# Two-layer equivariant graph network with residual layer norms: the whole hand-synchronised kernel and its host layout

A Trainium2 kernel in raw Bass, reviewed for correctness before it was run.

## The reference

~~~python
import numpy as np
import jax
import jax.numpy as jnp
def _softmax(x, axis=-1):
    return jax.nn.softmax(x, axis=axis)
def _gelu(x):
    return jax.nn.gelu(x, approximate=True)
def _silu(x):
    return jax.nn.silu(x)
def _sigmoid(x):
    return jax.nn.sigmoid(x)
def _layernorm(x, axis=-1, eps=1e-05):
    m = jnp.mean(x, axis=axis, keepdims=True)
    v = jnp.var(x, axis=axis, keepdims=True)
    return (x - m) / jnp.sqrt(v + eps)
def _scatter_add(tgt, idx, src, axis=0):
    return tgt.at[idx].add(src)
def _segment_sum(src, seg, n):
    return jax.ops.segment_sum(src, seg, n)
kernel_name = 'mk_gnn_resnorm_d2_gnn_r8_59f576'
def setup_inputs(seed: int=0):
    np.random.seed(seed)
    _w = jnp.asarray
    def _rec_inputs():
        import jax
        import jax.numpy as jnp
        _gk = jax.random.key(seed)
        x = -1.686e-05 + 1 * jax.random.normal(jax.random.fold_in(_gk, 1), (6250, 160), jnp.float32)
        _s = jax.random.randint(jax.random.fold_in(_gk, 2), (50000,), 0, 6250, jnp.int32)
        _d = jax.random.randint(jax.random.fold_in(_gk, 3), (50000,), 0, 6250, jnp.int32)
        _loop = jnp.arange(6250, dtype=jnp.int32)
        src = jnp.concatenate([_s, _d, _loop])
        dst = jnp.concatenate([_d, _s, _loop])
        _o = jnp.argsort(dst, stable=True)
        src = src[_o]
        dst = dst[_o]
        edge_attr_16 = -0.000191324 + 0.999809 * jax.random.normal(jax.random.fold_in(_gk, 12), (106250, 16), jnp.float32)
        edge_attr_4 = -0.000107899 + 1.00008 * jax.random.normal(jax.random.fold_in(_gk, 13), (106250, 4), jnp.float32)
        node_vec1 = jax.random.uniform(jax.random.fold_in(_gk, 15), (6250, 1), jnp.float32, 0.0, 1)
        return (x, src, dst, edge_attr_16, edge_attr_4, node_vec1)
    x, src, dst, edge_attr_16, edge_attr_4, node_vec1 = _rec_inputs()
    def _L0_gnn_setup():
        import jax, jax.numpy as jnp
        import numpy as np
        N, E = (6250, 100000)
        MUL0, MUL1 = (64, 32)
        D = MUL0 + 3 * MUL1
        INV3 = float(1.0 / np.sqrt(3.0))
        INV6 = float(1.0 / np.sqrt(6.0))
        C0 = float(1.0 / np.sqrt(MUL0 + MUL1))
        C1 = float(np.sqrt(3.0 / (MUL0 + 2 * MUL1)))
        LIN_S = float(1.0 / np.sqrt(MUL0))
        LIN_V = float(1.0 / np.sqrt(MUL1))
        key = jax.random.key(seed)
        ks = jax.random.split(key, 10)
        x = jax.random.normal(ks[0], (N, D), dtype=jnp.float32)
        sh = jax.random.normal(ks[1], (E, 4), dtype=jnp.float32)
        edge_index = jax.random.randint(ks[2], (2, E), 0, N, dtype=jnp.int64)
        W1 = jax.random.normal(ks[3], (MUL0, MUL0), dtype=jnp.float32)
        W2 = jax.random.normal(ks[4], (MUL1, MUL0), dtype=jnp.float32)
        W3 = jax.random.normal(ks[5], (MUL0, MUL1), dtype=jnp.float32)
        W4 = jax.random.normal(ks[6], (MUL1, MUL1), dtype=jnp.float32)
        W5 = jax.random.normal(ks[7], (MUL1, MUL1), dtype=jnp.float32)
        Ws = jax.random.normal(ks[8], (MUL0, MUL0), dtype=jnp.float32)
        Wv = jax.random.normal(ks[9], (MUL1, MUL1), dtype=jnp.float32)
        return {'x': x, 'sh': sh, 'W1': W1, 'W2': W2, 'W3': W3, 'W4': W4, 'W5': W5, 'Ws': Ws, 'Wv': Wv, 'edge_index': edge_index}
    _L0_gnn_all = _L0_gnn_setup()
    _L0_gnn_in = {k: v for k, v in _L0_gnn_all.items() if k in ('W1', 'W2', 'W3', 'W4', 'W5', 'Ws', 'Wv')}
    del _L0_gnn_all
    def _L1_gnn_setup():
        import jax, jax.numpy as jnp
        import numpy as np
        N = 2500
        E = 40000
        MUL0 = 64
        MUL1 = 32
        FC_IN = 16
        FC_H = 64
        WNUM = 192
        key = jax.random.key(seed)
        ks = jax.random.split(key, 16)
        return {'x': jax.random.normal(ks[0], (N, MUL0 + 3 * MUL1), jnp.float32), 'node_attr': jnp.ones((N, 1), jnp.float32), 'edge_scalars': jax.random.normal(ks[1], (E, FC_IN), jnp.float32), 'edge_attr_sh': jax.random.normal(ks[2], (E, 4), jnp.float32), 'edge_src': jax.random.randint(ks[3], (E,), 0, N), 'edge_dst': jax.random.randint(ks[4], (E,), 0, N), 'Wfc1': jax.random.normal(ks[5], (FC_IN, FC_H), jnp.float32), 'Wfc2': jax.random.normal(ks[6], (FC_H, WNUM), jnp.float32), 'Wsc0': jax.random.normal(ks[7], (MUL0, MUL0), jnp.float32), 'Wsc1': jax.random.normal(ks[8], (MUL1, MUL1), jnp.float32), 'Wl1_0': jax.random.normal(ks[9], (MUL0, MUL0), jnp.float32), 'Wl1_1': jax.random.normal(ks[10], (MUL1, MUL1), jnp.float32), 'Wl2_s': jax.random.normal(ks[11], (MUL0 + MUL1, MUL0), jnp.float32), 'Wl2_v': jax.random.normal(ks[12], (MUL0 + MUL1, MUL1), jnp.float32), 'Wa': 0.1 * jax.random.normal(ks[13], (MUL0 + MUL1, 1), jnp.float32)}
    _L1_gnn_all = _L1_gnn_setup()
    _L1_gnn_in = {k: v for k, v in _L1_gnn_all.items() if k in ('Wfc1', 'Wfc2', 'Wsc0', 'Wsc1', 'Wl1_0', 'Wl1_1', 'Wl2_s', 'Wl2_v', 'Wa')}
    del _L1_gnn_all
    return {'x': x, 'src': src, 'dst': dst, 'edge_attr_16': edge_attr_16, 'edge_attr_4': edge_attr_4, 'node_vec1': node_vec1, 'L0_gnn_W1': _L0_gnn_in['W1'], 'L0_gnn_W2': _L0_gnn_in['W2'], 'L0_gnn_W3': _L0_gnn_in['W3'], 'L0_gnn_W4': _L0_gnn_in['W4'], 'L0_gnn_W5': _L0_gnn_in['W5'], 'L0_gnn_Ws': _L0_gnn_in['Ws'], 'L0_gnn_Wv': _L0_gnn_in['Wv'], 'L1_gnn_Wfc1': _L1_gnn_in['Wfc1'], 'L1_gnn_Wfc2': _L1_gnn_in['Wfc2'], 'L1_gnn_Wsc0': _L1_gnn_in['Wsc0'], 'L1_gnn_Wsc1': _L1_gnn_in['Wsc1'], 'L1_gnn_Wl1_0': _L1_gnn_in['Wl1_0'], 'L1_gnn_Wl1_1': _L1_gnn_in['Wl1_1'], 'L1_gnn_Wl2_s': _L1_gnn_in['Wl2_s'], 'L1_gnn_Wl2_v': _L1_gnn_in['Wl2_v'], 'L1_gnn_Wa': _L1_gnn_in['Wa']}
def reference(x, src, dst, edge_attr_16, edge_attr_4, node_vec1, L0_gnn_W1, L0_gnn_W2, L0_gnn_W3, L0_gnn_W4, L0_gnn_W5, L0_gnn_Ws, L0_gnn_Wv, L1_gnn_Wfc1, L1_gnn_Wfc2, L1_gnn_Wsc0, L1_gnn_Wsc1, L1_gnn_Wl1_0, L1_gnn_Wl1_1, L1_gnn_Wl2_s, L1_gnn_Wl2_v, L1_gnn_Wa):
    import jax
    import jax.numpy as jnp
    def _L0_gnn_ref(x, sh, W1, W2, W3, W4, W5, Ws, Wv, edge_index):
        import jax, jax.numpy as jnp
        import numpy as np
        N, E = (6250, 100000)
        MUL0, MUL1 = (64, 32)
        D = MUL0 + 3 * MUL1
        INV3 = float(1.0 / np.sqrt(3.0))
        INV6 = float(1.0 / np.sqrt(6.0))
        C0 = float(1.0 / np.sqrt(MUL0 + MUL1))
        C1 = float(np.sqrt(3.0 / (MUL0 + 2 * MUL1)))
        LIN_S = float(1.0 / np.sqrt(MUL0))
        LIN_V = float(1.0 / np.sqrt(MUL1))
        n = x.shape[0]
        src, dst = (edge_index[0], edge_index[1])
        s = x[:, :MUL0]
        v = x[:, MUL0:].reshape(n, MUL1, 3)
        ss, vv = (s[src], v[src])
        e0 = sh[:, 0:1]
        e1 = sh[:, 1:4]
        dot = jnp.einsum('eui,ei->eu', vv, e1)
        out0 = C0 * (ss * e0 @ W1 + dot * INV3 @ W2)
        p3 = (ss @ W3)[:, :, None] * e1[:, None, :] * INV3
        p4 = jnp.einsum('eui,uw->ewi', vv * e0[:, :, None], W4) * INV3
        p5 = jnp.einsum('eui,uw->ewi', jnp.cross(vv, e1[:, None, :]), W5) * INV6
        out1 = C1 * (p3 + p4 + p5)
        m = jnp.concatenate([out0, out1.reshape(-1, 3 * MUL1)], axis=1)
        m_agg = jax.ops.segment_sum(m, dst, num_segments=n)
        hs = m_agg[:, :MUL0] @ Ws * LIN_S
        hv = jnp.einsum('nui,uw->nwi', m_agg[:, MUL0:].reshape(n, MUL1, 3), Wv) * LIN_V
        h = jnp.concatenate([hs, hv.reshape(n, 3 * MUL1)], axis=1)
        return x + jax.nn.relu(h)
    def _L1_gnn_ref(x, node_attr, edge_scalars, edge_attr_sh, edge_src, edge_dst, Wfc1, Wfc2, Wsc0, Wsc1, Wl1_0, Wl1_1, Wl2_s, Wl2_v, Wa):
        import jax, jax.numpy as jnp
        import numpy as np
        N = 2500
        E = 40000
        MUL0 = 64
        MUL1 = 32
        FC_IN = 16
        FC_H = 64
        WNUM = 192
        n = x.shape[0]
        x0 = x[:, :MUL0]
        x1 = x[:, MUL0:].reshape(n, MUL1, 3)
        a = node_attr
        h = jax.nn.silu(edge_scalars @ (Wfc1 / jnp.sqrt(jnp.float32(FC_IN))))
        w = h @ (Wfc2 / jnp.sqrt(jnp.float32(FC_H)))
        w0 = w[:, :64]
        w1 = w[:, 64:128]
        w2 = w[:, 128:160]
        w3 = w[:, 160:192]
        inv8 = 1.0 / jnp.sqrt(jnp.float32(MUL0))
        inv32 = 1.0 / jnp.sqrt(jnp.float32(MUL1))
        sc = jnp.concatenate([x0 @ Wsc0 * a * inv8, (jnp.einsum('num,uv->nvm', x1, Wsc1) * a[..., None] * inv32).reshape(n, 3 * MUL1)], axis=1)
        f0 = x0 @ Wl1_0 * a * inv8
        f1 = jnp.einsum('num,uv->nvm', x1, Wl1_1) * a[..., None] * inv32
        e0 = f0[edge_src]
        e1 = f1[edge_src]
        sh0 = edge_attr_sh[:, :1]
        sh1 = edge_attr_sh[:, 1:4]
        mid0 = w0 * e0 * sh0
        mid1 = w3 * jnp.einsum('eum,em->eu', e1, sh1) / jnp.sqrt(3.0)
        mid2 = w1[:, :, None] * e0[:, :, None] * sh1[:, None, :]
        mid3 = w2[:, :, None] * e1 * sh0[:, :, None]
        cnt = jnp.clip(jax.ops.segment_sum(jnp.ones(edge_dst.shape, x.dtype), edge_dst, num_segments=n), 1.0)
        def smean(v):
            s = jax.ops.segment_sum(v, edge_dst, num_segments=n)
            return s / cnt.reshape((n,) + (1,) * (v.ndim - 1))
        n0, n1 = (smean(mid0), smean(mid1))
        n2, n3 = (smean(mid2), smean(mid3))
        scal = jnp.concatenate([n0, n1], axis=1)
        vec = jnp.concatenate([n2, n3], axis=1)
        inv96 = 1.0 / jnp.sqrt(jnp.float32(MUL0 + MUL1))
        alpha = scal @ Wa * a * inv96
        out_s = scal @ Wl2_s * a * inv96
        out_v = jnp.einsum('num,uv->nvm', vec, Wl2_v) * a[..., None] * inv96
        conv = jnp.concatenate([out_s, out_v.reshape(n, 3 * MUL1)], axis=1)
        return sc + alpha * conv
    edge_index = jnp.stack([src, dst])
    x = _layernorm(x + _L0_gnn_ref(x, edge_attr_4, L0_gnn_W1, L0_gnn_W2, L0_gnn_W3, L0_gnn_W4, L0_gnn_W5, L0_gnn_Ws, L0_gnn_Wv, edge_index), axis=-1)
    x = _layernorm(x + _L1_gnn_ref(x, node_vec1, edge_attr_16, edge_attr_4, src, dst, L1_gnn_Wfc1, L1_gnn_Wfc2, L1_gnn_Wsc0, L1_gnn_Wsc1, L1_gnn_Wl1_0, L1_gnn_Wl1_1, L1_gnn_Wl2_s, L1_gnn_Wl2_v, L1_gnn_Wa), axis=-1)
    return x
_drawn_inputs = setup_inputs
def setup_inputs(seed=0):
    import zlib
    import numpy as np
    out = dict(_drawn_inputs(seed))
    spreads = {}
    factors = {'edge_attr_16': 8.0,
     'L1_gnn_Wfc1': 8.0,
     'L1_gnn_Wfc2': 8.0,
     'L1_gnn_Wl1_0': 8.0,
     'L1_gnn_Wl1_1': 8.0,
     'L1_gnn_Wl2_s': 8.0,
     'L1_gnn_Wl2_v': 8.0,
     'L1_gnn_Wa': 8.0}
    for name, (base, spread) in spreads.items():
        noise = np.random.default_rng([zlib.crc32(name.encode()), seed]).standard_normal(out[name].shape)
        drawn = base * np.exp(spread * noise) if base else spread * noise
        out[name] = jnp.asarray(drawn.astype(out[name].dtype))
    for name, factor in factors.items():
        out[name] = (out[name] * factor).astype(out[name].dtype)
    return out
~~~

## The kernel

A first version; none has passed the check yet.

The kernel runs both message-passing layers over destination-sorted edges in 278 groups of 384. Source rows are gathered by indirect DMA. A matmul with a masked one-hot matrix sums each group into a 32-node window, which is then transposed and added into a resident SBUF accumulator. Dense weights are applied per node tile after aggregation, with layer norm and residual fused there. Rings of two and four buffers, each with its own semaphore, let loads, gathers and the engines overlap, and a runtime pass loop covers groups that span more than 32 nodes.

~~~python
from contextlib import ExitStack
import concourse.bass as bass
import numpy as np
from concourse import mybir
F32 = mybir.dt.float32
BF16 = mybir.dt.bfloat16
I32 = mybir.dt.int32
ALU = mybir.AluOpType
ACT = mybir.ActivationFunctionType
AX = mybir.AxisListType
NODES, EDGES, D = 6250, 106250, 160
MUL0, MUL1 = 64, 32
FC_IN, FC_H, WNUM = 16, 64, 192
EPS = 1e-5
BLOCK = 128
GB = 3
W = 32
UB = 2 * GB
UNITS = -(-EDGES // (BLOCK * UB))
GROUPS = 2 * UNITS
BLOCKS = UB * UNITS
ROUNDS = (UNITS - 1) // 2
assert UNITS == 1 + 2 * ROUNDS
TILES = -(-NODES // 128)
NPAD = TILES * 128
SUMS_W = NPAD + W
FG = D // 32
SLOTS = 4
NO_NODE = 1 << 20
FAR = float(1 << 21)
C0 = float(1.0 / np.sqrt(MUL0 + MUL1))
C1 = float(np.sqrt(3.0 / (MUL0 + 2 * MUL1)))
INV3 = float(1.0 / np.sqrt(3.0))
INV6 = float(1.0 / np.sqrt(6.0))
LIN_S = float(1.0 / np.sqrt(MUL0))
LIN_V = float(1.0 / np.sqrt(MUL1))
INV96 = float(1.0 / np.sqrt(MUL0 + MUL1))
ONE = slice(0, 1)
class Slots:
    def __init__(self, sems, first):
        self.sems, self.first = sems, first
    def at(self, i, c):
        n = len(self.sems)
        i, c = i + c // n, c % n
        return self.sems[c], i + 1 + (c >= self.first)
    def exists(self, i, c):
        n = len(self.sems)
        return not isinstance(i, int) or i * n + c >= self.first - n
def wait(eng, slots, i, c, each=1):
    if slots.exists(i, c):
        sem, count = slots.at(i, c)
        eng.wait_ge(sem, count * each)
def gnn_kernel(nc, xp, src_u, dst_t, sh_t, es_u, node_a, L0s, L0v, L0scale, Ws, Wv,
               Wfc1, Wfc2, WnA, WnB, Wc1, iota_w, ident_d, out):
    nodes_x = nc.dram_tensor("nodes_x", [NPAD, D], F32, kind="Internal").ap()
    nodes_f = nc.dram_tensor("nodes_f", [NPAD, D], F32, kind="Internal").ap()
    ctx = ExitStack()
    with ctx:
        def sb(name, shape, dt=F32, scope=ctx):
            return scope.enter_context(nc.sbuf_tensor(name, shape, dt))
        def sem(name):
            return ctx.enter_context(nc.semaphore(name))
        sums = sb("sums", [128, FG, SUMS_W])
        dst_f = sb("dst_f", [128, BLOCKS])
        sh = sb("sh", [128, BLOCKS, 4])
        local = sb("local", [128, BLOCKS])
        far = sb("far", [128, BLOCKS])
        bases = sb("bases", [128, GROUPS])
        next_base = sb("next_base", [1, 1])
        base_i = sb("base_i", [1, GROUPS + 2], I32)
        iota = sb("iota", [128, W])
        ident = sb("ident", [128, 128])
        ones_b = sb("ones_b", [128, 1], BF16)
        ones_r = sb("ones_r", [1, 128])
        eps = sb("eps", [128, 1])
        a_t = sb("a_t", [128, TILES])
        wc0 = sb("wc0", [128, FG, D])
        wfc1 = sb("wfc1", [2 * FC_IN, 2 * FC_H])
        wfc2 = sb("wfc2", [128, WNUM])
        wnA = sb("wnA", [128, 2 * D])
        wnB = sb("wnB", [32, 2 * D])
        wc1 = sb("wc1", [128, FG, D + 1])
        gain = sb("gain", [128, TILES])
        small = sb("small", [128, 8])
        passes = sb("passes", [1, 4], I32)
        ps = ctx.enter_context(nc.psum_tensor("ps", [128, 8, 512], F32))
        def slots(name, n=SLOTS, first=2):
            return Slots([sem(f"{name}{c}") for c in range(n)], first)
        idx_loaded = slots("idx_loaded", 2, 1)
        es_loaded = slots("es_loaded", 2, 1)
        hit_done = slots("hit_done")
        M_done = slots("M_done")
        P_done = slots("P_done")
        h_done = slots("h_done", 2, 1)
        silu_done = slots("silu_done", 2, 1)
        w_done = slots("w_done")
        agg_done = slots("agg_done")
        T_done = slots("T_done")
        TT_done = slots("TT_done")
        sum_done = slots("sum_done")
        cnt_done = slots("cnt_done")
        edge_slots = [idx_loaded, es_loaded, hit_done, M_done, P_done, h_done, silu_done,
                      w_done, agg_done, T_done, TT_done, sum_done, cnt_done]
        upd = sem("upd")
        gather_turn = sem("gather_turn")
        edge_nums = sorted([s.num for e in edge_slots for s in e.sems] + [upd.num, gather_turn.num])
        assert edge_nums == list(range(edge_nums[0], edge_nums[0] + len(edge_nums)))
        edge_range = range(edge_nums[0], edge_nums[-1] + 1)
        gathered_by = [slots("gathered_l0_"), slots("gathered_l1_")]
        s_tab, s_w, s_wl, s_misc = sem("s_tab"), sem("s_w"), sem("s_wl"), sem("s_misc")
        s_zero, s_comp, s_compv = sem("s_zero"), sem("s_comp"), sem("s_compv")
        s_dve = sem("s_dve")
        layer0 = ExitStack()
        cnt = sb("cnt", [1, SUMS_W], scope=layer0)
        with ExitStack() as scope:
            l0s = sb("l0s", [MUL0, FG, 128], scope=scope)
            l0v = sb("l0v", [MUL1, 3, FG, 128], scope=scope)
            l0scale = sb("l0scale", [128, FG, D], scope=scope)
            ws = sb("ws", [MUL0, MUL0], scope=scope)
            wv = sb("wv", [MUL1, MUL1], scope=scope)
            dst_i = sb("dst_i", [128, BLOCKS], I32, scope=scope)
            block = scope.enter_context(nc.Block())
            loads = [(iota, iota_w), (ident, ident_d), (a_t, node_a), (ws, Ws), (wv, Wv), (l0s, L0s),
                     (l0v, L0v), (l0scale, L0scale), (wfc1, Wfc1), (wfc2, Wfc2), (wnA, WnA),
                     (wnB, WnB), (wc1, Wc1)]
            @block.sync
            def _(sp):
                sp.dma_start(dst_i[:, :], dst_t).then_inc(s_tab, 16)
                sp.dma_start(sh[:, :, :], sh_t).then_inc(s_tab, 16)
                for t, d in loads:
                    sp.dma_start(t[:], d).then_inc(s_w, 16)
                sp.wait_ge(s_tab, 32)
                sp.wait_ge(s_w, 16 * len(loads))
            @block.gpsimd
            def _(pool):
                nc.gpsimd.memset(sums[:, 0, :], 0.0).then_inc(s_zero, 1)
                nc.gpsimd.memset(cnt[:, :], 0.0).then_inc(s_zero, 1)
            @block.scalar
            def _(act):
                act.wait_ge(s_misc, 1)
                nc.scalar.activation(sums[:, 4, :], eps[:, 0:1].to_broadcast([128, SUMS_W]),
                                     ACT.Copy, scale=0.0).then_inc(s_zero, 1)
                nc.scalar.activation(sums[:, 3, :], eps[:, 0:1].to_broadcast([128, SUMS_W]),
                                     ACT.Copy, scale=0.0).then_inc(s_zero, 1)
            @block.tensor
            def _(pe):
                pe.wait_ge(s_w, 16 * len(loads))
                for g in range(FG):
                    if g >= 4:
                        pe.wait_ge(s_compv, g - 3)
                    nc.tensor.matmul(ps[:, g % 4, 0:MUL0], l0s[:, g, :], ws[:, :], start=True, stop=True)
                    for j in range(3):
                        o = MUL0 + MUL1 * j
                        last = nc.tensor.matmul(ps[:, g % 4, o:o + MUL1], l0v[:, j, g, :], wv[:, :],
                                                start=True, stop=True)
                    last.then_inc(s_comp, 1)
            @block.vector
            def _(dve):
                nc.vector.memset(eps[:, :], EPS).then_inc(s_misc, 1)
                nc.vector.memset(ones_b[:, :], 1.0)
                nc.vector.memset(ones_r[:, :], 1.0)
                nc.vector.memset(sums[:, 1:3, :], 0.0)
                dve.wait_ge(s_tab, 32)
                nc.vector.tensor_copy(dst_f[:, :], dst_i[:, :])
                dve.wait_ge(s_w, 16 * len(loads))
                for g in range(FG):
                    dve.wait_ge(s_comp, g + 1)
                    nc.vector.tensor_tensor(wc0[:, g, :], ps[:, g % 4, 0:D], l0scale[:, g, :],
                                            ALU.mult).then_inc(s_compv, 1)
                nc.vector.tensor_scalar(wfc1[:, :], wfc1[:, :], FC_IN ** -0.5, None, ALU.mult)
                nc.vector.tensor_scalar(wfc2[:, 0:160], wfc2[:, 0:160], FC_H ** -0.5, None, ALU.mult)
                nc.vector.tensor_scalar(wfc2[:, 160:192], wfc2[:, 160:192], FC_H ** -0.5 * INV3, None,
                                        ALU.mult)
                nc.vector.tensor_scalar(wnA[0:64, :], wnA[0:64, :], LIN_S, None, ALU.mult)
                nc.vector.tensor_scalar(wnA[64:128, :], wnA[64:128, :], LIN_V, None, ALU.mult)
                nc.vector.tensor_scalar(wnB[:, :], wnB[:, :], LIN_V, None, ALU.mult)
        def windows(name):
            s_row, s_bc, s_max, s_maxT = (sem(f"{name}_{x}") for x in ("row", "bc", "max", "maxT"))
            s_v = sem(f"{name}_v")
            with ExitStack() as scope:
                bases_w = sb(f"{name}_work", [128, BLOCKS], scope=scope)[:, :]
                block = scope.enter_context(nc.Block())
                @block.tensor
                def _(pe):
                    pe.wait_ge(s_row, 1)
                    nc.tensor.matmul(ps[:, 0, 0:GROUPS], ones_r[:, :], bases[0:1, :], start=True,
                                     stop=True).then_inc(s_bc, 1)
                    pe.wait_ge(s_max, 1)
                    nc.tensor.transpose(ps[0:1, 1, 0:128], small[:, 0:1], ident[:, :]).then_inc(s_maxT, 1)
                @block.vector
                def _(dve):
                    done = [0]
                    def chain(ins):
                        done[0] += 1
                        ins.then_inc(s_v, 1)
                        dve.wait_ge(s_v, done[0])
                    nc.vector.tensor_copy(bases[0:1, :], dst_f[0:1, 0:BLOCKS:GB]).then_inc(s_row, 1)
                    dve.wait_ge(s_bc, 1)
                    chain(nc.vector.tensor_copy(bases[:, :], ps[:, 0, 0:GROUPS]))
                    chain(nc.vector.tensor_tensor(
                        local[:, :].rearrange("p (g c) -> p g c", c=GB),
                        dst_f[:, :].rearrange("p (g c) -> p g c", c=GB),
                        bases[:, :].unsqueeze(2).to_broadcast([128, GROUPS, GB]), ALU.subtract))
                    chain(nc.vector.tensor_scalar(far[:, :], local[:, :], 0.0, FAR, ALU.is_ge, ALU.mult))
                    chain(nc.vector.scalar_tensor_tensor(far[:, :], local[:, :], float(W), far[:, :],
                                                         ALU.is_lt, ALU.mult))
                    chain(nc.vector.tensor_tensor(far[:, :], far[:, :], dst_f[:, :], ALU.add))
                    chain(nc.vector.tensor_scalar(bases_w, far[:, :], float(NODES), None, ALU.is_lt))
                    chain(nc.vector.scalar_tensor_tensor(bases_w, far[:, :], 1.0, bases_w, ALU.add,
                                                         ALU.mult))
                    nc.vector.tensor_reduce(small[:, 0:1], bases_w, AX.X, ALU.max).then_inc(s_max, 1)
                    nc.vector.tensor_scalar(base_i[:, 0:GROUPS], bases[0:1, :], float(NODES), None,
                                            ALU.min)
                    nc.vector.memset(next_base[:, :], -float(W))
                    chain(nc.vector.tensor_scalar(far[:, :], far[:, :], float(W), None, ALU.add))
                    dve.wait_ge(s_maxT, 1)
                    chain(nc.vector.tensor_reduce(small[0:1, 1:2], ps[0:1, 1, 0:128], AX.X, ALU.max))
                    chain(nc.vector.tensor_scalar(passes[0:1, 0:1], small[0:1, 1:2], 2.0 * W - 1, None,
                                                  ALU.add))
                    nc.vector.tensor_scalar(passes[0:1, 0:1], passes[0:1, 0:1], W.bit_length() - 1, None,
                                            ALU.logical_shift_right)
        def edge_pass(layer, p):
            gathered = gathered_by[layer]
            def wait_gathered(eng, i, c):
                if gathered.exists(i, c):
                    sem_, count = gathered.at(i, c)
                    per_pass = ROUNDS + (c % SLOTS >= 2)
                    eng.wait_ge(sem_, (count + p * per_pass) * (16 * GB))
            table = nodes_f if layer else xp
            used = P_done if layer else agg_done
            with ExitStack() as scope:
                def ring(name, shape, dt=F32):
                    return sb(f"{name}{layer}", shape, dt, scope)
                idx = ring("idx", [128, 2, UB], I32)
                rows = ring("rows", [128, SLOTS, GB, D])
                hit = ring("hit", [128, 2, GB, W], BF16)
                M = ring("M", [128, 2, GB, 4, W])
                T = ring("T", [128, 2, D])
                TT = ring("TT", [128, FG, W])
                if layer:
                    es = ring("es", [2 * FC_IN, 2, GB * BLOCK])
                    hT = ring("hT", [128, 2, GB * BLOCK])
                    P = ring("P", [128, 2, GB, 2, D])
                block = scope.enter_context(nc.Block())
                @block.sync
                def _(sp):
                    def unit(i, j):
                        u = 1 + 2 * i + j
                        for c in (2 * j, 2 * j + 1):
                            wait_gathered(sp, i, c - 4)
                        sem_, _ = idx_loaded.at(i, j)
                        sp.dma_start(idx[:, j, :], src_u[bass.ds(u, 1), :, :].rearrange("u p b -> p (u b)")
                                     ).then_inc(sem_, 16)
                        if layer:
                            wait(sp, h_done, i, j - 2)
                            sem_, _ = es_loaded.at(i, j)
                            sp.dma_start(es[:, j, :], es_u[bass.ds(u, 1), :, :].rearrange("u p b -> p (u b)")
                                         ).then_inc(sem_, 16)
                    unit(-1, 1)
                    with sp.Fori(0, ROUNDS) as i:
                        unit(i, 0)
                        unit(i, 1)
                @block.gpsimd
                def _(pool):
                    def group(i, c):
                        wait(pool, idx_loaded, i, c // 2, 16)
                        wait(pool, used, i, c - SLOTS)
                        pool.sem_inc(gather_turn)
                        sem_, _ = gathered.at(i, c)
                        for b in range(GB):
                            k = GB * (c % 2) + b
                            pool.indirect_dma_start(
                                out=rows[:, c, b, :], out_offset=None, in_=table,
                                in_offset=bass.IndirectOffsetOnAxis(ap=idx[:, c // 2, k:k + 1], axis=0)
                            ).then_inc(sem_, 16)
                    for c in (2, 3):
                        group(-1, c)
                    with pool.Fori(0, ROUNDS) as i:
                        for c in range(SLOTS):
                            group(i, c)
                @block.tensor
                def _(pe):
                    def h(i, j):
                        wait(pe, es_loaded, i, j, 16)
                        wait(pe, silu_done, i, j - 1)
                        s_, _ = h_done.at(i, j)
                        nc.tensor.matmul(ps[:, 0, 0:GB * BLOCK], wfc1[:, :], es[:, j % 2, :], start=True,
                                         stop=True).then_inc(s_, 1)
                    def weights(i, c):
                        c, i = c % SLOTS, i + c // SLOTS
                        if c % 2 == 0:
                            wait(pe, silu_done, i, c // 2)
                        wait(pe, P_done, i, c - 2)
                        half = slice(64 * (c % 2), 64 * (c % 2) + 64)
                        s_, _ = w_done.at(i, c)
                        for b in range(GB):
                            o = 256 * b
                            last = nc.tensor.matmul(
                                ps[:, 1 + 2 * (c % 2) + o // 512, o % 512:o % 512 + WNUM],
                                hT[half, c // 2, b * BLOCK:(b + 1) * BLOCK], wfc2[half, :],
                                start=True, stop=True)
                        last.then_inc(s_, 1)
                    def aggregate(i, c):
                        wait(pe, M_done, i, c)
                        if layer:
                            wait(pe, P_done, i, c)
                        else:
                            wait_gathered(pe, i, c)
                        wait(pe, T_done, i, c - 2)
                        s_, _ = agg_done.at(i, c)
                        bank = 5 + c % 2
                        for b in range(GB):
                            f = dict(start=b == 0, stop=b == GB - 1)
                            m = M[:, c % 2, b, :, :].rearrange("p k w -> p (k w)")
                            if layer:
                                nc.tensor.matmul(ps[0:96, bank, 0:D], m[:, 0:96], P[:, c % 2, b, 1, :], **f)
                                last = nc.tensor.matmul(ps[96:128, bank, 0:D], m[:, 96:128],
                                                        P[:, c % 2, b, 0, :], **f)
                            else:
                                last = nc.tensor.matmul(ps[:, bank, 0:D], m, rows[:, c, b, :], **f)
                        if not layer:
                            wait(pe, cnt_done, i, c - 2)
                            for b in range(GB):
                                last = nc.tensor.matmul(ps[0:1, 1 + c % 2, 0:W], ones_b[:, :],
                                                        hit[:, c % 2, b, :], start=b == 0, stop=b == GB - 1)
                        last.then_inc(s_, 1)
                    def group(i, c, last=False):
                        if layer and not last:
                            if c % 2 == 0:
                                h(i + (c + 2) // 4, (c // 2 + 1) % 2)
                            weights(i, c + 1)
                        elif layer and c % 2 == 0:
                            weights(i, c + 1)
                        aggregate(i, c)
                    if layer:
                        h(-1, 1)
                        weights(-1, 2)
                    for c in (2, 3):
                        group(-1, c)
                    with pe.Fori(0, ROUNDS - 1) as i:
                        for c in range(SLOTS):
                            group(i, c)
                    for c in range(SLOTS):
                        group(ROUNDS - 1, c, last=c >= 2)
                @block.scalar
                def _(act):
                    def silu(i, j):
                        wait(act, h_done, i, j)
                        for c in (2 * j, 2 * j + 1):
                            wait(act, w_done, i, c - 4)
                        s_, _ = silu_done.at(i, j)
                        nc.scalar.activation(hT[:, j % 2, :], ps[:, 0, 0:GB * BLOCK], ACT.Silu).then_inc(s_, 1)
                    def group(i, c, last=False):
                        if layer and c % 2 == 0 and not last:
                            silu(i + (c + 2) // 4, (c // 2 + 1) % 2)
                        wait(act, agg_done, i, c)
                        wait(act, TT_done, i, c - 2)
                        s_, _ = T_done.at(i, c)
                        nc.scalar.activation(T[:, c % 2, :], ps[:, 5 + c % 2, 0:D], ACT.Copy).then_inc(s_, 1)
                    if layer:
                        silu(-1, 1)
                    for c in (2, 3):
                        group(-1, c)
                    with act.Fori(0, ROUNDS - 1) as i:
                        for c in range(SLOTS):
                            group(i, c)
                    for c in range(SLOTS):
                        group(ROUNDS - 1, c, last=c >= 2)
                @block.vector
                def _(dve):
                    def mask(i, c):
                        t = 2 + SLOTS * i + c
                        wait(dve, agg_done, i, c - 2)
                        s_, _ = hit_done.at(i, c)
                        loc = local[:, bass.ds(GB * t, GB)]
                        nc.vector.tensor_tensor(
                            hit[:, c % 2, :, :], iota[:, :].unsqueeze(1).to_broadcast([128, GB, W]),
                            loc.unsqueeze(2).to_broadcast([128, GB, W]), ALU.is_equal).then_inc(s_, 1)
                        wait(dve, hit_done, i, c)
                        s_, _ = M_done.at(i, c)
                        nc.vector.tensor_tensor(
                            M[:, c % 2, :, :, :],
                            hit[:, c % 2, :, :].unsqueeze(2).to_broadcast([128, GB, 4, W]),
                            sh[:, bass.ds(GB * t, GB), :].unsqueeze(3).to_broadcast([128, GB, 4, W]),
                            ALU.mult).then_inc(s_, 1)
                    def product(i, c):
                        wait_gathered(dve, i, c)
                        wait(dve, w_done, i, c)
                        w = ps[:, 1 + 2 * (c % 2):3 + 2 * (c % 2), :].rearrange("p a b -> p (a b)")
                        w = w[:, 0:256 * GB].rearrange("p (c q) -> p c q", q=256)
                        r = rows[:, c, :, :]
                        p = P[:, c % 2, :, :, :]
                        nc.vector.tensor_tensor(
                            p[:, :, :, 0:MUL0], w[:, :, 0:128].rearrange("p c (h f) -> p c h f", h=2),
                            r[:, :, 0:MUL0].unsqueeze(2).to_broadcast([128, GB, 2, MUL0]), ALU.mult)
                        for half in range(2):
                            o = 128 + MUL1 * half
                            s_, _ = P_done.at(i, c)
                            last = nc.vector.tensor_tensor(
                                p[:, :, half, MUL0:D].rearrange("p c (i f) -> p c i f", i=3),
                                w[:, :, o:o + MUL1].unsqueeze(2).to_broadcast([128, GB, 3, MUL1]),
                                r[:, :, MUL0:D].rearrange("p c (i f) -> p c i f", i=3), ALU.mult)
                        last.then_inc(s_, 1)
                    def add(i, c, base):
                        wait(dve, T_done, i, c)
                        wait(dve, sum_done, i, c - 1)
                        s_, _ = TT_done.at(i, c)
                        nc.vector.transpose(TT[:, :, :].rearrange("p g w -> p (g w)"),
                                            T[:, c % 2, :]).then_inc(s_, 1)
                        wait(dve, TT_done, i, c)
                        s_, _ = sum_done.at(i, c)
                        window = sums[:, :, bass.ds(base, W)]
                        if not layer:
                            s2, _ = cnt_done.at(i, c)
                            cw = cnt[0:1, bass.ds(base, W)]
                            nc.vector.tensor_tensor(cw, cw, ps[0:1, 1 + c % 2, 0:W], ALU.add).then_inc(s2, 1)
                            wait(dve, cnt_done, i, c)
                        nc.vector.tensor_tensor(window, window, TT[:, :, :], ALU.add).then_inc(s_, 1)
                    def load_bases(first, n):
                        _, v = nc.values_load_multi_w_load_instructions(
                            base_i[0:1, bass.ds(first, n)], engines=(mybir.EngineType.DVE,),
                            min_val=0, max_val=NODES,
                            skip_runtime_bounds_check_because="the windows' stage clamps them")
                        return v
                    def group(i, c, base):
                        mask(i, c)
                        if layer:
                            product(i, c)
                        if base is not None:
                            add(i, c - 1, base)
                    b0, = load_bases(0, 1)
                    group(-1, 2, None)
                    group(-1, 3, b0)
                    with dve.Fori(0, ROUNDS) as i:
                        b = load_bases(1 + SLOTS * i, SLOTS)
                        for c in range(SLOTS):
                            group(i, c, b[c])
                    b0, = load_bases(GROUPS - 1, 1)
                    add(ROUNDS - 1, SLOTS - 1, b0)
                    wait(dve, sum_done, ROUNDS - 1, SLOTS - 1)
                    nc.vector.tensor_scalar(far[:, :], far[:, :], -float(W), None, ALU.add).then_inc(upd, 1)
                    nc.vector.tensor_scalar(next_base[:, :], next_base[:, :], float(W), None,
                                            ALU.add).then_inc(upd, 1)
                    dve.wait_ge(upd, 2)
                    nc.vector.tensor_copy(local[:, :], far[:, :])
                    nc.vector.tensor_copy(base_i[0:1, 0:GROUPS], next_base[:, 0:1].to_broadcast([1, GROUPS]))
        def edge_passes(layer):
            end = nc.values_load(passes[0:1, 0:1], min_val=1, max_val=2 + NODES // W,
                                 skip_runtime_bounds_check_because="far is at most NODES")
            with nc.Fori(0, end) as p:
                nc.gpsimd.sem_clear(edge_range)
                nc.all_engine_barrier()
                edge_pass(layer, p)
        windows("win0")
        edge_passes(0)
        def layer_norm(dve, chain, bufs, k, y_, xn, s_var, s_std, n):
            stats, mv, rstd = bufs
            chain(nc.vector.bn_stats(stats[:, k, :], y_))
            nc.vector.bn_aggr(mv[:, k, :], stats[:, k, :]).then_inc(s_var, 1)
            dve.wait_ge(s_std, n + 1)
            chain(nc.vector.reciprocal(rstd[:, k, 1:2], rstd[:, k, 0:1]))
            return nc.vector.tensor_scalar(xn, y_, mv[:, k, 0:1], rstd[:, k, 1:2], ALU.subtract, ALU.mult)
        n_x, n_m, n_y, n_var, n_std, n_x1, n_tr, n_trc, n_fn, n_out = (
            sem(f"n_{k}") for k in ("x", "m", "y", "var", "std", "x1", "tr", "trc", "fn", "out"))
        n_xl = [sem("n_xl0"), sem("n_xl1")]
        n_st = [sem("n_st0"), sem("n_st1")]
        n_v, n_z, n_c, n_zw = sem("n_v"), sem("n_z"), sem("n_c"), sem("n_zw")
        with ExitStack() as scope:
            xt, y, x1, f_t, r_t = (sb(f"n_{k}", [128, 2, D], scope=scope) for k in ("xt", "y", "x1", "f", "r"))
            stats, mv, rstd = (sb(f"n_{k}", [128, 2, q], scope=scope) for k, q in (("st", 6), ("mv", 2), ("rs", 2)))
            x1A = sb("x1A", [128, 2, 128], scope=scope)
            x1B = sb("x1B", [32, 2, 128], scope=scope)
            zero = sb("zero", [128, FG, 128], scope=scope)
            block = scope.enter_context(nc.Block())
            @block.sync
            def _(sp):
                for n in range(TILES):
                    if n >= 2:
                        sp.wait_ge(n_x1, n - 1)
                    sp.dma_start(xt[:, n % 2, :], xp[128 * n:128 * n + 128, :]).then_inc(n_xl[n % 2], 16)
                    if n >= 1:
                        m = n - 1
                        sp.wait_ge(n_out, m + 1)
                        rowsn = slice(128 * m, 128 * m + 128)
                        sp.dma_start(nodes_f[rowsn, :], f_t[:, m % 2, :]).then_inc(n_st[m % 2], 16)
                        sp.dma_start(nodes_x[rowsn, :], r_t[:, m % 2, :]).then_inc(n_st[m % 2], 16)
                    sp.wait_ge(n_m, n + 1)
                    if n == 0:
                        sp.wait_ge(n_zw, 1)
                    sp.dma_start(sums[:, :, 128 * n:128 * n + 128], zero[:, :, :]).then_inc(n_z, 16)
                sp.dma_start(sums[:, :, NPAD:SUMS_W], zero[:, :, 0:W]).then_inc(n_z, 16)
                m = TILES - 1
                sp.wait_ge(n_out, m + 1)
                rowsn = slice(128 * m, 128 * m + 128)
                sp.dma_start(nodes_f[rowsn, :], f_t[:, m % 2, :]).then_inc(n_st[m % 2], 16)
                sp.dma_start(nodes_x[rowsn, :], r_t[:, m % 2, :]).then_inc(n_st[m % 2], 16)
                for q in range(2):
                    sp.wait_ge(n_st[q], 32 * ((TILES + 1 - q) // 2))
                sp.wait_ge(n_z, 16 * (TILES + 1))
            @block.tensor
            def _(pe):
                def sums_out(n):
                    if n >= 2:
                        pe.wait_ge(n_y, n - 1)
                    for g in range(FG):
                        last = nc.tensor.matmul(ps[:, n % 2, 0:D], sums[:, g, 128 * n:128 * n + 128],
                                                wc0[:, g, :], start=g == 0, stop=g == FG - 1)
                    last.then_inc(n_m, 1)
                for n in range(TILES):
                    last = nc.tensor.matmul(ps[:, 7, n:n + 1], cnt[0:1, 128 * n:128 * n + 128],
                                            ones_r[0:1, 0:1], start=True, stop=True)
                last.then_inc(n_c, 1)
                sums_out(0)
                for n in range(TILES):
                    if n + 1 < TILES:
                        sums_out(n + 1)
                    pe.wait_ge(n_x1, n + 1)
                    if n >= 1:
                        pe.wait_ge(n_trc, n)
                    nc.tensor.transpose(ps[:, 2, 0:128], x1[:, n % 2, 0:128], ident[:, :])
                    nc.tensor.transpose(ps[0:32, 2, 128:256], x1[:, n % 2, 128:160],
                                        ident[:, :]).then_inc(n_tr, 1)
                    pe.wait_ge(n_trc, n + 1)
                    if n >= 2:
                        pe.wait_ge(n_out, n - 1)
                    nc.tensor.matmul(ps[:, 4 + n % 2, 0:2 * D], x1A[:, n % 2, :], wnA[:, :], start=True,
                                     stop=False)
                    nc.tensor.matmul(ps[:, 4 + n % 2, 0:2 * D], x1B[:, n % 2, :], wnB[:, :], start=False,
                                     stop=True).then_inc(n_fn, 1)
            @block.scalar
            def _(act):
                for n in range(TILES):
                    act.wait_ge(n_var, n + 1)
                    nc.scalar.activation(rstd[:, n % 2, 0:1], mv[:, n % 2, 1:2], ACT.Sqrt,
                                         bias=eps[:, 0:1]).then_inc(n_std, 1)
                    act.wait_ge(n_tr, n + 1)
                    if n >= 2:
                        act.wait_ge(n_fn, n - 1)
                    nc.scalar.activation(x1B[:, n % 2, :], ps[0:32, 2, 128:256], ACT.Copy)
                    nc.scalar.activation(x1A[:, n % 2, :], ps[:, 2, 0:128], ACT.Copy).then_inc(n_trc, 1)
            @block.vector
            def _(dve):
                done = [0]
                def chain(ins):
                    done[0] += 1
                    ins.then_inc(n_v, 1)
                    dve.wait_ge(n_v, done[0])
                def node_out(n):
                    k = n % 2
                    dve.wait_ge(n_fn, n + 1)
                    if n >= 2:
                        dve.wait_ge(n_st[k], 32 * (n // 2))
                    nc.vector.tensor_scalar(f_t[:, k, :], ps[:, 4 + k, 0:D], a_t[:, n:n + 1], None, ALU.mult)
                    nc.vector.scalar_tensor_tensor(r_t[:, k, :], ps[:, 4 + k, D:2 * D], a_t[:, n:n + 1],
                                                   x1[:, k, :], ALU.mult, ALU.add).then_inc(n_out, 1)
                nc.vector.memset(zero[:, :, :], 0.0).then_inc(n_zw, 1)
                dve.wait_ge(n_c, 1)
                chain(nc.vector.tensor_scalar(gain[:, :], ps[:, 7, 0:TILES], 1.0, None, ALU.max))
                chain(nc.vector.reciprocal(gain[:, :], gain[:, :]))
                chain(nc.vector.scalar_tensor_tensor(gain[:, :], gain[:, :], INV96, a_t[:, :], ALU.mult,
                                                     ALU.mult))
                for n in range(TILES):
                    k = n % 2
                    dve.wait_ge(n_xl[k], 16 * (n // 2 + 1))
                    dve.wait_ge(n_m, n + 1)
                    ins = nc.vector.scalar_tensor_tensor(y[:, k, :], ps[:, k, 0:D], 0.0, xt[:, k, :],
                                                         ALU.max, ALU.add)
                    ins.then_inc(n_y, 1)
                    dve.wait_ge(n_y, n + 1)
                    chain(nc.vector.tensor_tensor(y[:, k, :], y[:, k, :], xt[:, k, :], ALU.add))
                    if n >= 2:
                        dve.wait_ge(n_out, n - 1)
                    layer_norm(dve, chain, (stats, mv, rstd), k, y[:, k, :], x1[:, k, :], n_var, n_std, n).then_inc(n_x1, 1)
                    if n >= 1:
                        node_out(n - 1)
                node_out(TILES - 1)
        layer0.close()
        windows("win1")
        edge_passes(1)
        e_m, e_cs, e_y, e_var, e_std, e_o, e_v = (
            sem(f"e_{k}") for k in ("m", "cs", "y", "var", "std", "o", "v"))
        e_xl = [sem("e_xl0"), sem("e_xl1")]
        e_st = [sem("e_st0"), sem("e_st1")]
        with ExitStack() as scope:
            xt, y, o_t = (sb(f"e_{k}", [128, 2, D], scope=scope) for k in ("xt", "y", "o"))
            c_s = sb("e_cs", [128, 2, D + 1], scope=scope)
            stats, mv, rstd = (sb(f"e_{k}", [128, 2, q], scope=scope) for k, q in (("st", 6), ("mv", 2), ("rs", 2)))
            block = scope.enter_context(nc.Block())
            @block.sync
            def _(sp):
                for n in range(TILES):
                    if n >= 2:
                        sp.wait_ge(e_y, n - 1)
                    sp.dma_start(xt[:, n % 2, :], nodes_x[128 * n:128 * n + 128, :]).then_inc(e_xl[n % 2], 16)
            @block.gpsimd
            def _(pool):
                for n in range(TILES):
                    pool.wait_ge(e_o, n + 1)
                    size = min(128, NODES - 128 * n)
                    pool.dma_start(out[128 * n:128 * n + size, :], o_t[0:size, n % 2, :]
                                   ).then_inc(e_st[n % 2], 16)
                for q in range(2):
                    pool.wait_ge(e_st[q], 16 * ((TILES + 1 - q) // 2))
            @block.tensor
            def _(pe):
                for n in range(TILES):
                    if n >= 2:
                        pe.wait_ge(e_cs, n - 1)
                    for g in range(FG):
                        last = nc.tensor.matmul(ps[:, n % 2, 0:D + 1], sums[:, g, 128 * n:128 * n + 128],
                                                wc1[:, g, :], start=g == 0, stop=g == FG - 1)
                    last.then_inc(e_m, 1)
            @block.scalar
            def _(act):
                for n in range(TILES):
                    act.wait_ge(e_var, n + 1)
                    nc.scalar.activation(rstd[:, n % 2, 0:1], mv[:, n % 2, 1:2], ACT.Sqrt,
                                         bias=eps[:, 0:1]).then_inc(e_std, 1)
            @block.vector
            def _(dve):
                done = [0]
                def chain(ins):
                    done[0] += 1
                    ins.then_inc(e_v, 1)
                    dve.wait_ge(e_v, done[0])
                for n in range(TILES):
                    k = n % 2
                    dve.wait_ge(e_m, n + 1)
                    nc.vector.tensor_scalar(c_s[:, k, :], ps[:, k, 0:D + 1], gain[:, n:n + 1], None,
                                            ALU.mult).then_inc(e_cs, 1)
                    dve.wait_ge(e_cs, n + 1)
                    dve.wait_ge(e_xl[k], 16 * (n // 2 + 1))
                    nc.vector.scalar_tensor_tensor(y[:, k, :], c_s[:, k, 0:D], c_s[:, k, D:D + 1],
                                                   xt[:, k, :], ALU.mult, ALU.add).then_inc(e_y, 1)
                    dve.wait_ge(e_y, n + 1)
                    if n >= 2:
                        dve.wait_ge(e_st[k], 16 * (n // 2))
                    layer_norm(dve, chain, (stats, mv, rstd), k, y[:, k, :], o_t[:, k, :], e_var, e_std, n).then_inc(e_o, 1)
PERM = np.concatenate([np.arange(MUL0)] + [MUL0 + 3 * np.arange(MUL1) + i for i in range(3)])
SH_ORDER = [1, 2, 3, 0]
def _scales():
    s = np.zeros((4, 32, FG, D), np.float32)
    for g in range(FG):
        i = g - 2
        for k in range(3):
            if i < 0:
                s[k, :, g, MUL0 + 32 * k:MUL0 + 32 * k + 32] = C1 * INV3 * LIN_V
            elif i == k:
                s[k, :, g, 0:MUL0] = C0 * INV3 * LIN_S
            else:
                o = MUL0 + 32 * (3 - i - k)
                s[k, :, g, o:o + 32] = C1 * INV6 * LIN_V * (1.0 if k == (i + 1) % 3 else -1.0)
        if i < 0:
            s[3, :, g, 0:MUL0] = C0 * LIN_S
        else:
            s[3, :, g, MUL0 + 32 * i:MUL0 + 32 * i + 32] = C1 * INV3 * LIN_V
    return s.reshape(128, FG, D)
def _layout(x, src, dst, edge_attr_16, edge_attr_4, node_vec1, L0_gnn_W1, L0_gnn_W2, L0_gnn_W3,
            L0_gnn_W4, L0_gnn_W5, L0_gnn_Ws, L0_gnn_Wv, L1_gnn_Wfc1, L1_gnn_Wfc2, L1_gnn_Wsc0,
            L1_gnn_Wsc1, L1_gnn_Wl1_0, L1_gnn_Wl1_1, L1_gnn_Wl2_s, L1_gnn_Wl2_v, L1_gnn_Wa):
    f = np.float32
    pad = BLOCKS * BLOCK - EDGES
    xp = np.zeros((NPAD, D), f)
    xp[:NODES] = x[:, PERM]
    src_u = np.pad(src, (0, pad)).reshape(UNITS, UB, BLOCK).transpose(0, 2, 1)
    dst_t = np.pad(dst, (0, pad), constant_values=NO_NODE).reshape(BLOCKS, BLOCK).T
    sh_t = np.pad(edge_attr_4, ((0, pad), (0, 0)))[:, SH_ORDER].reshape(BLOCKS, BLOCK, 4).transpose(1, 0, 2)
    es_u = np.pad(edge_attr_16, ((0, pad), (0, 0))).reshape(UNITS, 2, GB * BLOCK, FC_IN)
    es_u = es_u.transpose(0, 1, 3, 2).reshape(UNITS, 2 * FC_IN, GB * BLOCK)
    node_a = np.pad(node_vec1[:, 0], (0, NPAD - NODES)).reshape(TILES, 128).T
    l0s = np.zeros((MUL0, FG, 128), f)
    l0v = np.zeros((MUL1, 3, FG, 128), f)
    for g in range(FG):
        i = g - 2
        rows = slice(32 * g, 32 * g + 32)
        for k in range(3):
            at = slice(32 * k, 32 * k + 32)
            if i < 0:
                l0v[:, k, g, at] = L0_gnn_W3[rows].T
            elif i == k:
                l0s[:, g, at] = L0_gnn_W2.T
            else:
                l0v[:, 3 - i - k, g, at] = L0_gnn_W5.T
        if i < 0:
            l0s[:, g, 96:128] = L0_gnn_W1[rows].T
        else:
            l0v[:, i, g, 96:128] = L0_gnn_W4.T
    wfc1 = np.zeros((2 * FC_IN, 2 * FC_H), f)
    wfc1[:FC_IN, :FC_H] = wfc1[FC_IN:, FC_H:] = L1_gnn_Wfc1
    wfc2 = np.concatenate([L1_gnn_Wfc2, L1_gnn_Wfc2])
    wn = np.zeros((D, 2 * D), f)
    wn[:MUL0, :MUL0], wn[:MUL0, D:D + MUL0] = L1_gnn_Wl1_0, L1_gnn_Wsc0
    for i in range(3):
        at = slice(MUL0 + 32 * i, MUL0 + 32 * i + 32)
        wn[at, at] = L1_gnn_Wl1_1
        wn[at, slice(at.start + D, at.stop + D)] = L1_gnn_Wsc1
    wc1 = np.zeros((4, 32, FG, D + 1), f)
    for g in range(FG):
        i = g - 2
        rows = slice(32 * g, 32 * g + 32)
        for k in range(3):
            if i < 0:
                wc1[k, :, g, MUL0 + 32 * k:MUL0 + 32 * k + 32] = L1_gnn_Wl2_v[rows]
            elif i == k:
                wc1[k, :, g, 0:MUL0] = L1_gnn_Wl2_s[MUL0:]
                wc1[k, :, g, D:] = L1_gnn_Wa[MUL0:]
        if i < 0:
            wc1[3, :, g, 0:MUL0] = L1_gnn_Wl2_s[rows]
            wc1[3, :, g, D:] = L1_gnn_Wa[rows]
        else:
            wc1[3, :, g, MUL0 + 32 * i:MUL0 + 32 * i + 32] = L1_gnn_Wl2_v[MUL0:]
    return {
        "xp": xp, "src_u": src_u, "dst_t": dst_t, "sh_t": sh_t, "es_u": es_u, "node_a": node_a,
        "L0s": l0s, "L0v": l0v, "L0scale": _scales(), "Ws": L0_gnn_Ws, "Wv": L0_gnn_Wv,
        "Wfc1": wfc1, "Wfc2": wfc2, "WnA": wn[:128], "WnB": wn[128:],
        "Wc1": wc1.reshape(128, FG, D + 1),
        "iota_w": np.tile(np.arange(W, dtype=f), (128, 1)), "ident_d": np.eye(128, dtype=f),
    }
def kernel(**inputs):
    import concourse.bacc as bacc
    from concourse.bass_utils import run_bass_kernel_spmd
    nc = bacc.Bacc("TRN2", target_bir_lowering=False, num_devices=1)
    laid = _layout(**{k: np.asarray(v) for k, v in inputs.items()})
    arrays, args = {}, []
    for name, a in laid.items():
        a = np.ascontiguousarray(a)
        arrays[f"in_{name}"] = a
        args.append(nc.dram_tensor(f"in_{name}", a.shape, mybir.dt.from_np(a.dtype), kind="ExternalInput").ap())
    args.append(nc.dram_tensor("out_0", (NODES, D), F32, kind="ExternalOutput").ap())
    gnn_kernel(nc, *args)
    r = run_bass_kernel_spmd(nc, [arrays], core_ids=[0])
    got = r.results[0]["out_0"]
    out = np.empty((NODES, D), np.float32)
    out[:, PERM] = got
    return out
~~~

## The check

The check is the build for the chip, then a run in the instruction-level simulator with its race detector on. The run must end, and the outputs must be finite and agree with the reference within bounds. The ways it can end:

A. it passes
B. a data race: two accesses to the same memory (SBUF, PSUM or DRAM) that nothing orders, a PSUM bank conflict among them
C. a semaphore race: a wait that different increments can meet, or an increment or clear that is not ordered with a wait and can change what the wait sees
D. deadlock or hang: instructions wait on each other for ever, whether the build finds the cycle, the simulator stops, or the run times out
E. NaN or inf turns up in an output or on the way
F. wrong values: finite, but they differ from the reference by more than the check allows
G. a read of memory that was never written or still holds another tile's data, or an access out of bounds
H. the build refuses the kernel: no space, an operand or instruction that the hardware rules do not allow, or a check of the builder such as low-precision accumulation
I. the chip stops the program with an error

## The review, before the run

**Semaphore arithmetic.** The sizes are `UNITS`=139, `ROUNDS`=69, `GROUPS`=278, `BLOCKS`=834. `Slots.at` returns `i + 1 + (c >= first)`. The prologue (-1,2) gives count 1, (0,0) gives 1 and (0,2) gives 2, which is right. A look-back such as (i,0-4) gives count i, so it is free at i=0. (i,-2) gives i+1, which is the prologue's increment.

`wait_gathered` uses 48 per group and `per_pass` of 69 or 70, matching three gathers of 16 on each slot. No slot's next gathers can be issued before its earlier full count has been consumed. The pool waits on `used`, and SP withholds `idx` until both gathers are in.

**Edge-pass buffers, layer 0.**
- `rows[c]` is freed by `agg_done(c-4)`.
- `hit` and `M` are freed by `agg_done(c-2)`.
- Banks 5 and 6 are freed by `T_done(c-2)`.
- `T` is freed by `TT_done(c-2)`, and the single `TT` by `sum_done(c-1)`.
- Count banks 1 and 2 are freed by `cnt_done(c-2)`.
- Overlapping `sums` and `cnt` windows are ordered by `sum_done` and `cnt_done`, which DVE itself waits on.

**Edge-pass buffers, layer 1.**
- `es` is freed by `h_done`, bank 0 by `silu_done`, and `hT` by `w_done(c-4)`.
- Banks 1–2 and 3–4 are freed by `P_done(c-2)`.
- `P` is covered because `mask` has already waited for `agg_done(c-2)`.
- PE runs `h` one unit ahead and weights one group ahead. ACT runs `silu` before the copy that could block it. Tracing (-1,2) to (0,3) and the peeled last round shows no cycle. `h` runs 139 times on both sides.

**Clears.** `sem_clear(edge_range)` follows a block end and precedes `all_engine_barrier`. The gather semaphores are never cleared and carry a `p` term instead.

**Windows.** Group 277 is all padding, so `local`=0 and it hits. Its base clamps to 6250, its `sh` is 0, and only padding rows receive anything. The highest column is 6281, below `SUMS_W`=6304. A 384-edge group spans about 23 nodes, and exceeding 32 is more than six sigma away. Thus `passes` is (0+63)>>5 = 1. Bases load at 0, then 1+4i to 4+4i, then 277, which matches the delayed `add(i, c - 1, base)`.

**Node and final stages.**
- The sums matmul alternates banks 0 and 1 against `n_y`. Bank 2 is guarded by `n_trc`, and banks 4 and 5 by `n_out`.
- `f_t` and `r_t` are guarded by `n_st[k]` at 32*(n//2), with final totals for 25 and 24 tiles.
- Zeroing `sums` waits for `n_m`.
- SP waits for `n_out` of tile n-1 only after issuing `xt` for n, so DVE can reach `node_out(n-1)`.
- The final stage's `e_` semaphores count the same way.

**Same-engine hazards.** Dependent DVE pairs mostly go through `chain` or an explicit self-wait. Where one increment covers several writes (`product`, `x1B` then `x1A`), it sits on the last, and these queues are FIFO.

**Layout and numerics.** `PERM`, `SH_ORDER`, the cross-product signs, `INV3`/`INV6` and the block transpose agree with the reference. The only bf16 data are exact 0/1 masks and ones. `FAR`+`NO_NODE` is below 2^24. Padding rows have variance 0, and eps keeps them finite. The 8x factors lead to products of about 1e6, safe in fp32.

**Space.** Persistent SBUF is about 164 KB, `cnt` 25 KB and setup scratch 17 KB: 206 KB in all. The Trainium skill's "SBUF — State Buffer" gives about 208 KiB usable (212,992 bytes). The fit is tight but it holds.

**Least trusted.** The layer-1 pair `ps[0:96, bank, 0:D]` and `ps[96:128, bank, 0:D]` interleaves two open accumulation groups in one bank, each with its own start. The Trainium skill's "PSUM — Partial Sum Buffer" says a start clears only the quadrants written and that groups in different quadrants are independent. The first touches quadrants 0–2 and the second quadrant 3, so sums survive. Output partition 96 with 32 columns is a legal column tile.

A smaller doubt is the static range of the gather wait: (about 71 + 196*70)*48 is roughly 660,000 if the builder bounds it, although the run reaches only 3,360.

Chances: A 63%, B 7%, C 4%, D 4%, E 2%, F 6%, G 3%, H 10%, I 1%.

Forecast: A.

## The result

The version passed the check.

## Why

No earlier try and no run with a part left out is shown. The pass decides the outcome; the reasons below come from the code.

**Gather counts.** Three gathers raise one slot semaphore by 16 each, and readers ask for the whole 48: `eng.wait_ge(sem_, (count + p * per_pass) * (16 * GB))`. The next three on that slot wait for `wait(pool, used, i, c - SLOTS)`, so increments of two groups never mix below a full count. Without the factor `GB`, a reader could start after one gather's worth of increments. Slots 0 and 1 serve 69 groups per pass, slots 2 and 3 serve 70, which matches `ROUNDS + (c % SLOTS >= 2)`. These semaphores lie outside `edge_range`. Without the `p` term, a second pass would find its waits already met.

**Two open accumulations in one bank.** In layer 1 `ps[0:96, bank, 0:D]` and `ps[96:128, bank, 0:D]` alternate over three blocks, each with `start=b == 0`. The split falls on a quadrant edge, so by the PSUM rule cited in the review neither start clears the other's bits. If the two groups shared a quadrant on different columns, on a chip the second start would make the first group's next matmul overwrite block 0's sum, giving finite wrong values.

**Window accumulation.** A group spans about 384/17, or 23 nodes, so neighbouring 32-column windows overlap. `wait(dve, sum_done, i, c - 1)` orders the previous add before the next transpose into the single `TT` and before the next update of `sums`. Without it no wait would name that earlier add.

**Two-deep PSUM use.** Banks 5 and 6 return to PE through `wait(pe, T_done, i, c - 2)`. The layer-1 weight banks return through `wait(pe, P_done, i, c - 2)`, and the layer-0 count banks through `wait(pe, cnt_done, i, c - 2)`. In this code each of the three is also implied by another wait. DVE has passed `T_done` and `cnt_done` of group c - 2 before it issues the mask whose `M_done` PE waits for, and PE has already waited for `P_done` of c - 2 in `aggregate`. Weakening one of them alone would therefore not by itself open a race.

**No cycle in layer 1.** PE calls `h` 1+1+136+1 = 139 times, once per unit. In each group but the last `weights(i, c + 1)` precedes `aggregate(i, c)`, and ACT issues `silu` before it waits on `agg_done`. The peeled last round asks for no unit beyond the last.

**Padding.** Group 276 holds 266 real edges and group 277 none. `constant_values=NO_NODE` keeps group 276's padding out of every window, and group 277 lands at the clamped base 6250, a padding row. Padding with 0 would have put group 277's 384 hits into node 0's count and spoiled its layer-1 mean.

**Space.** Persistent tensors take about 163.5 kB. The peak is the setup stage, about 205.9 kB with `cnt`, under the about 208 KiB usable. `layer0.close()` matters too: with `cnt` kept, the layer-1 edge pass would need about 215.7 kB.

**Not settled.** Whether the second pass ever ran is not shown; the review's estimate of the group spans puts the count at one, so the `p` term and the moved windows are probably untested. The margin to the error bound is not printed. Nothing shown waits on `gather_turn`, so its purpose is open. That a block's end orders all engines before `sem_clear` is inferred from the clean race check.

## On a chip

No chip run is shown. The Trainium skill's "VectorE: DVE Perf Modes" describes a trn2 bug in which dense completion increments from one engine can deadlock another; this edge loop raises semaphores from several engines in every group, and the simulator result shown does not say whether that is modelled. The quadrant-wise clearing that layer 1 needs is measured behaviour by the PSUM page cited in the review, but this kernel's use of it on silicon is not run.

## The review in hindsight

The review forecast A and was right. The deciding step was working the ring counts from the prologue: "(-1,2) gives count 1, (0,0) gives 1 and (0,2) gives 2", and then the look-backs, so that each reuse could be tied to a definite increment. Its least-trusted place, the two interleaved groups of layer 1, was closed by the quadrant rule together with the fact that partition 96 is a quadrant edge.

There is one real gap. `pool.sem_inc(gather_turn)` is never discussed, though it is a bare increment with no waiter in the code and it belongs to the cleared range. It needed one line: the Pool queue raises it and is also the queue that issues `sem_clear`.

The space check adds up only the setup stage. That is indeed the peak, but the layer-1 sum, which depends on `layer0.close()`, is not written out.

## What to carry to other kernels

Where several DMAs share one semaphore, check that readers wait for the full count of the group and that the next group cannot be issued before that count is consumed. Semaphores left out of a clear need a per-pass offset that matches each slot's own trip count.
Two accumulations that each begin with a start flag may stay open at once in one PSUM bank only in different 32-partition quadrants; check the partition split before the start flags.
For padded, sorted edge lists, follow the padding index through base, mask, clamp and count.
